# A change to a kernel

A Trainium2 kernel in Tile for eight cores. Each change is traced through the code before it is run; then its result is given, and at the end why.

## The inputs

From the reference program:

~~~python
kernel_name = 'mk_sandwich_d2_jaxref_r8_893c63'
~~~

The reference program's inputs, by name, type and shape, before any split over the cores:

~~~text
L0_attn_x: bfloat16 [4, 512, 256]
L0_attn_A_log: bfloat16 [256, 16]
L0_attn_D: bfloat16 [256]
L0_attn_W_xproj: bfloat16 [96, 256]
L0_attn_W_dt: bfloat16 [256, 64]
L0_attn_b_dt: bfloat16 [256]
L0_ffn_gamma: bfloat16 [256]
L0_ffn_beta: bfloat16 [256]
L0_ffn_weight: bfloat16 [256, 256]
L0_ffn_bias: bfloat16 [256]
L0_ffn_alpha: bfloat16 [256]
L1_attn_W_delta: bfloat16 [256, 128]
L1_attn_W_dt: bfloat16 [128, 256]
L1_attn_b_dt: bfloat16 [256]
L1_attn_W_B: bfloat16 [256, 16]
L1_attn_W_C: bfloat16 [256, 16]
L1_attn_A_log: bfloat16 [256, 16]
L1_attn_D: bfloat16 [256]
L1_ffn_gate_w: bfloat16 [16, 256]
L1_ffn_w1: bfloat16 [16, 176, 256]
L1_ffn_w2: bfloat16 [16, 256, 176]
L1_ffn_w3: bfloat16 [16, 176, 256]
L1_ffn_sw1: bfloat16 [352, 256]
L1_ffn_sw2: bfloat16 [256, 352]
L1_ffn_sw3: bfloat16 [352, 256]
~~~

## The kernel

This version passes the check below.

~~~python
from concourse import mybir
from concourse import replica_groups as rg
from concourse.masks import make_identity
F32 = mybir.dt.float32
BF = mybir.dt.bfloat16
HF = mybir.dt.float16
AF = mybir.ActivationFunctionType
ALU = mybir.AluOpType
ET = mybir.EngineType
EPS = 1e-5
NG = 8
SEG = 130
def input_shard_spec():
    return {}
def kernel(tc, ins, outs):
    nc = tc.nc
    V, S, P, T = nc.vector, nc.scalar, nc.gpsimd, nc.tensor
    out = outs[0]
    with (
        tc.sbuf_pool(name="const", bufs=1) as cst,
        tc.sbuf_pool(name="work", bufs=2) as wk,
        tc.psum_pool(name="big", bufs=2) as pbig,
        tc.psum_pool(name="misc", bufs=2) as pmisc,
        tc.psum_pool(name="acc", bufs=2) as pacc,
        tc.manual_schedule(),
    ):
        st_in = [[cst.tile([128, 32], HF, name=f"sti{l}{c}") for c in range(2)] for l in range(2)]
        st_out = [[cst.tile([128, 32], HF, name=f"sto{l}{c}") for c in range(2)] for l in range(2)]
        og = cst.tile([128, 8, 2, 256], BF, name="og")
        WG = [cst.tile([128, 8, 768], BF, name=f"wg{s}") for s in range(3)]
        shared = [st_in[l][c][:] for l in range(2) for c in range(2)] + [og[:]] + [w[:] for w in WG]
        xs2 = cst.tile([128, 2, 256], BF, name="xs2")
        xs = [xs2[:, c, :] for c in range(2)]
        w1n = cst.tile([128, 3, 256], BF, name="w1n")
        w3n = cst.tile([128, 3, 256], BF, name="w3n")
        w2n = cst.tile([128, 2, 384], BF, name="w2n")
        def arms(engines):
            for arm in tc.SwitchCoreId(engines, n=128):
                yield arm.logical, arm.logical % 8, arm.node_id_4
        S.preload_act_table_set("natural_log_exp_and_others")
        x_in = ins["L0_attn_x"]
        for _, r, _n in arms([ET.SP]):
            b, q = r // 2, r % 2
            nc.sync.dma_start(
                out=xs2[:], in_=x_in[b].rearrange("(c q p) d -> q p c d", c=2, q=2)[q]
            )
        def load(shape, src, name, dt=BF):
            t = cst.tile(shape, dt, name=name)
            nc.sync.dma_start(out=t[:], in_=src)
            return t
        def brow(src, name):
            return load([128, 256], src[:].unsqueeze(0).broadcast_to([128, 256]), name)
        wx = load([96, 256], ins["L0_attn_W_xproj"][:, :], "wx")
        wdt0 = load([128, 2, 64], ins["L0_attn_W_dt"][:, :].rearrange("(k p) r -> p k r", p=128), "wdt0")
        al0 = load([128, 2, 16], ins["L0_attn_A_log"][:, :].rearrange("(k p) n -> p k n", p=128), "al0")
        bd0 = load([1, 256], ins["L0_attn_b_dt"][:].unsqueeze(0), "bd0")
        al1 = load([128, 2, 16], ins["L1_attn_A_log"][:, :].rearrange("(k p) n -> p k n", p=128), "al1")
        D0 = brow(ins["L0_attn_D"], "D0")
        fw = load([128, 2, 256], ins["L0_ffn_weight"][:, :].rearrange("(k p) i -> p k i", p=128), "fw")
        gbr = cst.tile([4, 128], BF, name="gbr")
        nc.sync.dma_start(out=gbr[0:2, :], in_=ins["L0_ffn_gamma"][:].rearrange("(k p) -> k p", p=128))
        nc.sync.dma_start(out=gbr[2:4, :], in_=ins["L0_ffn_beta"][:].rearrange("(k p) -> k p", p=128))
        fbias = load([1, 256], ins["L0_ffn_bias"][:].unsqueeze(0), "fbias")
        alpha = brow(ins["L0_ffn_alpha"], "alpha")
        w1f = ins["L1_ffn_w1"][:, :, :].rearrange("e i d -> (e i) d")
        w3f = ins["L1_ffn_w3"][:, :, :].rearrange("e i d -> (e i) d")
        w2, sw1, sw2, sw3 = ins["L1_ffn_w2"], ins["L1_ffn_sw1"], ins["L1_ffn_sw2"], ins["L1_ffn_sw3"]
        for _, r, _n in arms([ET.SP]):
            j0 = r * 384
            nr = min(384, 2816 - j0)
            ns = nr // 128
            nc.sync.dma_start(out=w1n[:, 0:ns, :], in_=w1f[j0:j0 + nr, :].rearrange("(s p) d -> p s d", p=128))
            nc.sync.dma_start(out=w3n[:, 0:ns, :], in_=w3f[j0:j0 + nr, :].rearrange("(s p) d -> p s d", p=128))
            j = j0
            while j < j0 + nr:
                e = j // 176
                je = min((e + 1) * 176, j0 + nr)
                nc.sync.dma_start(
                    out=w2n[:, :, j - j0:je - j0],
                    in_=w2[e, :, j - e * 176:je - e * 176].rearrange("(k p) i -> p k i", p=128),
                )
                j = je
            if ns < 3:
                ms = (3 - ns) * 128
                nc.sync.dma_start(out=w1n[:, ns:3, :], in_=sw1[0:ms, :].rearrange("(s p) d -> p s d", p=128))
                nc.sync.dma_start(out=w3n[:, ns:3, :], in_=sw3[0:ms, :].rearrange("(s p) d -> p s d", p=128))
                nc.sync.dma_start(out=w2n[:, :, nr:384], in_=sw2[:, 0:ms].rearrange("(k p) i -> p k i", p=128))
        wdel = load([128, 2, 128], ins["L1_attn_W_delta"][:, :].rearrange("(k p) r -> p k r", p=128), "wdel")
        wdt1 = load([128, 256], ins["L1_attn_W_dt"][:, :], "wdt1")
        bd1 = load([1, 256], ins["L1_attn_b_dt"][:].unsqueeze(0), "bd1")
        wbc = cst.tile([128, 2, 32], BF, name="wbc")
        nc.sync.dma_start(out=wbc[:, :, 0:16], in_=ins["L1_attn_W_B"][:, :].rearrange("(k p) n -> p k n", p=128))
        nc.sync.dma_start(out=wbc[:, :, 16:32], in_=ins["L1_attn_W_C"][:, :].rearrange("(k p) n -> p k n", p=128))
        D1 = brow(ins["L1_attn_D"], "D1")
        gw = load([16, 256], ins["L1_ffn_gate_w"][:, :], "gw")
        s1n = load([96, 256], sw1[256:352, :], "s1n")
        s3n = load([96, 256], sw3[256:352, :], "s3n")
        s2n = load([128, 2, 96], sw2[:, 256:352].rearrange("(k p) i -> p k i", p=128), "s2n")
        idf = cst.tile([128, 128], F32, name="idf")
        idh = cst.tile([128, 128], HF, name="idh")
        idb = cst.tile([128, 128], BF, name="idb")
        epst = cst.tile([128, 2], F32, name="epst")
        P.memset(epst[:, 0:1], EPS)
        P.memset(epst[:, 1:2], EPS * EPS)
        make_identity(nc, idb[:])
        P.tensor_copy(idh[:], idb[:])
        P.tensor_copy(idf[:], idb[:])
        ones = cst.tile([1, 128], BF, name="ones")
        P.memset(ones[:], 1.0)
        zrow = cst.tile([1, 256], BF, name="zrow")
        P.memset(zrow[:], 0.0)
        NAA = 5
        aas = [cst.tile([128, NG, SEG], F32, name=f"aa{i}") for i in range(NAA)]
        bbs = [cst.tile([128, NG, SEG], HF, name=f"bb{i}") for i in range(NAA)]
        for i in range(NAA):
            P.memset(aas[i][:, :, 0:2], 0.0)
            P.memset(bbs[i][:, :, 0:1], 0.0)
        for l in range(2):
            for c in range(2):
                P.memset(st_in[l][c][:], 0.0)
        def mps(shape, dt=F32):
            return pmisc.tile(shape, dt, name="mps")
        with tc.collective(replica_groups=[list(range(8))], shared_outs=shared, sems=20) as cc:
            sst = {}
            si = 0
            for l in range(2):
                for c in range(2):
                    for g in range(4):
                        sst[l, c, g] = cc.sems[si]
                        si += 1
            s_out = cc.sems[si:si + 2]
            s_w = cc.sems[si + 2]
            for _, r, _n in arms([ET.Pool]):
                for l in range(2):
                    for c in range(2):
                        for g4 in range(4):
                            if r % 2 == 1 or c == 1:
                                cc.wait_inc(sst[l, c, g4], 16, acquire=[st_in[l][c][:, g4 * 8:(g4 + 1) * 8]])
            selE = cst.tile([16, 16, 176], HF, name="selE")
            def rstd_of(var_ap, scale=1.0, eps=0):
                r = wk.tile([128, 1], F32, name="rstd", bufs=8)
                S.activation(r[:], var_ap, AF.Ln, bias=epst[:, eps:eps + 1], scale=scale)
                S.activation(r[:], r[:], AF.Exp, scale=-0.5)
                return r
            def stats(src):
                st = wk.tile([128, 6], F32, name="st", bufs=8)
                mv = wk.tile([128, 2], F32, name="mv", bufs=8)
                V.bn_stats(st[:], src)
                V.bn_aggr(mv[:], st[:])
                return mv
            def transposed(src16, name):
                ps = mps([128, 2, 128], HF)
                for k in range(2):
                    T.transpose(ps[:, k, :], src16[:, k * 128:(k + 1) * 128], idh[:])
                xT = wk.tile([128, 2, 128], HF, name=name, bufs=4)
                S.copy(xT[:], ps[:])
                return xT
            def neg_exp(al, name):
                a = cst.tile([128, 32], F32, name=name)
                S.activation(a[:], al[:].rearrange("p k n -> p (k n)"), AF.Exp)
                return a
            dg = [cst.tile([128, 32, 128], HF, name=f"dg{l}") for l in range(2)]
            wxT = cst.tile([128, 2, 96], BF, name="wxT")
            wdT0 = cst.tile([64, 256], BF, name="wdT0")
            pres = {}
            def attn_pre(l, c, x):
                first = l == 0 and c == 0
                mv = stats(x)
                rs = rstd_of(mv[:, 1:2])
                yield
                xh = wk.tile([128, 256], HF, name="xh")
                V.tensor_scalar(xh[:], x, mv[:, 0:1], rs[:], ALU.subtract, ALU.mult)
                xT = transposed(xh, "xT")
                yield
                xn = wk.tile([128, 256], F32, name="xn")
                V.tensor_scalar(xn[:], x, mv[:, 0:1], rs[:], ALU.subtract, ALU.mult)
                dx = wk.tile([128, 256], F32, name="dx")
                V.tensor_tensor(dx[:], xn[:], (D0, D1)[l][:], ALU.mult)
                if l == 0:
                    ps = mps([96, 128])
                    for k in range(2):
                        T.matmul(ps[:], wxT[:, k, :], xT[:, k, :], start=(k == 0), stop=(k == 1))
                    pj = wk.tile([96, 128], HF, name="pj")
                    S.copy(pj[:], ps[:])
                    dtp, bc, base = pj[0:64, :], pj[64:96, :], 64
                else:
                    ps = mps([128, 128])
                    for k in range(2):
                        T.matmul(ps[:], wdel[:, k, :], xT[:, k, :], start=(k == 0), stop=(k == 1))
                    dpt = wk.tile([128, 128], HF, name="dpt")
                    S.copy(dpt[:], ps[:])
                    ps2 = mps([32, 128])
                    for k in range(2):
                        T.matmul(ps2[:], wbc[:, k, :], xT[:, k, :], start=(k == 0), stop=(k == 1))
                    bct = wk.tile([32, 128], HF, name="bct")
                    S.copy(bct[:], ps2[:])
                    dtp, bc, base = dpt[:], bct[:], 0
                yield
                wdT = wdT0 if l == 0 else wdt1
                bd = bd0 if l == 0 else bd1
                ps = mps([128, 2, 128])
                for k in range(2):
                    T.matmul(ps[:, k, :], wdT[:, k * 128:(k + 1) * 128], dtp, start=True, stop=False)
                    T.matmul(ps[:, k, :], bd[:, k * 128:(k + 1) * 128], ones[:], start=False, stop=True)
                e = wk.tile([128, 2, 128], F32, name="sp")
                S.activation(e[:], ps[:], AF.Abs)
                S.activation(e[:], e[:], AF.Exp, scale=-1.0)
                S.activation(e[:], e[:], AF.Ln, bias=1.0)
                yield
                BC = [wk.tile([128, 16, 128], HF, name=f"bc{i}") for i in range(2)]
                def bcast(i, g, eng):
                    pb = pbig.tile([128, NG, 128], F32, name="pb")
                    for n in range(NG):
                        row = base + i * 16 + g * NG + n
                        T.matmul(
                            pb[:, n, :], idh[base:base + 32, row:row + 1].broadcast_to([32, 128]), bc,
                            start=True, stop=True,
                        )
                    (V.tensor_copy if eng is V else S.copy)(BC[i][:, g * NG:(g + 1) * NG, :], pb[:])
                if first:
                    bcast(0, 0, V)
                dt = wk.tile([128, 2, 128], HF, name="dt")
                V.scalar_tensor_tensor(dt[:], ps[:], 0.0, e[:], ALU.max, ALU.add)
                u = wk.tile([128, 2, 128], HF, name="u")
                V.tensor_tensor(u[:], dt[:], xT[:], ALU.mult)
                pres[l, c] = p = dict(dx=dx, dt=dt, u=u, B=BC[0], C=BC[1])
                if not first:
                    bcast(0, 0, S)
                p["ready"] = 1
                yield
                bcast(0, 1, S)
                p["ready"] = 4
                yield
                bcast(1, 0, S)
                yield
                bcast(1, 1, S)
                p["c"] = True
            aab, bbb = [None] * 16, [None] * 16
            yps = {}
            STG = [(0, 0), (0, 1), (1, 0), (1, 1)]
            def can_prep(i):
                p = pres.get(STG[i // 4])
                return p is not None and p.get("ready", 0) > min(i % 2, 1)
            def prep(i):
                l, c = STG[i // 4]
                p = pres[l, c]
                k, g = divmod(i % 4, 2)
                aa, bb = aas[i % NAA], bbs[i % NAA]
                pd = pbig.tile([128, NG, 128], F32, name="pb")
                for n in range(NG):
                    T.matmul(pd[:, n, :], dg[l][:, (i % 4) * NG + n, :], p["dt"][:, k, :], start=True, stop=True)
                S.activation(aa[:, :, 2:SEG], pd[:], AF.Exp)
                (V if i < 2 else P).tensor_tensor(
                    bb[:, :, 2:SEG],
                    p["u"][:, k, :].unsqueeze(1).broadcast_to([128, NG, 128]),
                    p["B"][:, g * NG:(g + 1) * NG, :],
                    ALU.mult,
                )
            def scan(i):
                l, c = STG[i // 4]
                g4 = i % 4
                aa, bb = aas[i % NAA], bbs[i % NAA]
                if g4 == 0:
                    yps[l, c] = yp = pacc.tile([128, 256], F32, name="yp")
                    T.matmul(yp[:], zrow[:, 0:128], zrow[:], start=True, stop=False, skip_group_check=True)
                V.tensor_copy(bb[:, :, 1:2], st_in[l][c][:, g4 * 8:(g4 + 1) * 8].unsqueeze(2))
                hh = wk.tile([128, NG, SEG], HF, name="hh")
                V.tensor_tensor_scan(
                    hh[:].rearrange("p n t -> p (n t)"),
                    aa[:].rearrange("p n t -> p (n t)"),
                    bb[:].rearrange("p n t -> p (n t)"),
                    0.0, ALU.mult, ALU.add,
                )
                so = st_out[l][c]
                V.tensor_copy(so[:, g4 * 8:(g4 + 1) * 8].unsqueeze(2), hh[:, :, SEG - 1:SEG])
                for lg, r, node in arms([ET.Pool]):
                    dc = c if r % 2 == 0 else 1
                    if r % 2 == 0 or c == 0:
                        pi = rg.get_cc_xor_peer_info(lg, 1, node_id_4=node)
                        cc.remote_dma(
                            st_in[l][dc][:, g4 * 8:(g4 + 1) * 8], so[:, g4 * 8:(g4 + 1) * 8],
                            remote_sem=sst[l, dc, g4], pid=pi.peer_pid,
                            routing_id=pi.peer_routing_id, dma_engine_mask=pi.peer_dma_mask,
                        )
                return hh
            def readout(i, hh):
                l, c = STG[i // 4]
                k, g = divmod(i % 4, 2)
                yp = yps[l, c]
                hc = wk.tile([128, NG, 128], HF, name="hc")
                V.tensor_tensor(hc[:], hh[:, :, 2:SEG], pres[l, c]["C"][:, g * NG:(g + 1) * NG, :], ALU.mult)
                for n in range(NG):
                    T.matmul(
                        yp[:, k * 128:(k + 1) * 128], hc[:, n, :], idh[:], start=False,
                        stop=(i % 4 == 3 and n == NG - 1), skip_group_check=True,
                    )
            def yout(l, c):
                y = wk.tile([128, 256], F32, name="y")
                V.tensor_tensor(y[:], yps[l, c][:], pres[l, c]["dx"][:], ALU.add)
                return y
            def residual(x, y_ap, name, res, outap=None):
                mv = stats(y_ap)
                rs = rstd_of(mv[:, 1:2])
                yield
                t = wk.tile([128, 256], F32, name="rt")
                V.tensor_scalar(t[:], y_ap, mv[:, 0:1], rs[:], ALU.subtract, ALU.mult)
                if outap is None:
                    xo = wk.tile([128, 256], F32, name=name)
                    V.tensor_tensor(xo[:], t[:], x, ALU.add)
                    res[name] = xo[:]
                else:
                    V.tensor_tensor(outap, t[:], x, ALU.add)
            X = {}
            def ffn(c):
                y = yout(0, c)
                yield from residual(xs[c], y[:], f"x1_{c}", X)
                x = X[f"x1_{c}"]
                mv = stats(x)
                rs = rstd_of(mv[:, 1:2], scale=1.0 + EPS, eps=1)
                yield
                z = wk.tile([128, 256], F32, name="z")
                V.tensor_scalar(z[:], x, mv[:, 0:1], rs[:], ALU.subtract, ALU.mult)
                ps = mps([128, 2, 128])
                for k in range(2):
                    T.transpose(ps[:, k, :], z[:, k * 128:(k + 1) * 128], idf[:])
                aT = wk.tile([128, 2, 128], BF, name="aT")
                for k in range(2):
                    S.activation(aT[:, k, :], ps[:, k, :], AF.Sign, scale=gbf[:, k:k + 1], bias=gbf[:, 2 + k:3 + k])
                yield
                fp = mps([128, 256])
                T.matmul(fp[:], aT[:, 0, :], fwT[:, 0, :], start=True, stop=False)
                T.matmul(fp[:], aT[:, 1, :], fwT[:, 1, :], start=False, stop=False)
                T.matmul(fp[:], ones[:], fbias[:], start=False, stop=True)
                f = wk.tile([128, 256], F32, name="f")
                V.tensor_tensor(f[:], fp[:], alpha[:], ALU.mult)
                yield from residual(x, f[:], f"x2_{c}", X)
                yield from attn_pre(1, c, X[f"x2_{c}"])
            def moe(c):
                last = c == 1
                y = yout(1, c)
                yield from residual(X[f"x2_{c}"], y[:], f"x3_{c}", X)
                x = X[f"x3_{c}"]
                mv = stats(x)
                rs = rstd_of(mv[:, 1:2])
                yield
                xh = wk.tile([128, 256], HF, name="xh")
                V.tensor_scalar(xh[:], x, mv[:, 0:1], rs[:], ALU.subtract, ALU.mult)
                xT = transposed(xh, "xT")
                yield
                gp = mps([128, 16])
                for k in range(2):
                    T.matmul(gp[:], xT[:, k, :], gwT[:, k, :], start=(k == 0), stop=(k == 1))
                order = [r * 3 + s for s in range(3) for r in range(8)] + [24]
                groups = [order[i:i + 4] for i in range(0, 25, 4)]
                acc = pacc.tile([128, 256], F32, name="yp")
                wr = wk.tile([128, 24, 128], BF, name="wr")
                pend = {}
                def up(gi):
                    gr = groups[gi]
                    nb = len(gr)
                    R = 96 if gr[0] == 24 else 128
                    pab = pbig.tile([128, 2, 4, 128], F32, name="pb")
                    for i, j in enumerate(gr):
                        for m in range(2):
                            for k in range(2):
                                if j < 24:
                                    o = m * 256 + k * 128
                                    lh = WG[j % 3][:, j // 3, o:o + 128]
                                else:
                                    lh = sT[:, m, k, :]
                                T.matmul(pab[0:R, m, i, :], lh, xT[:, k, :], start=(k == 0), stop=(k == 1))
                    sl = wk.tile([128, 4, 128], BF, name="sl")
                    S.activation(sl[0:R, 0:nb, :], pab[0:R, 0, 0:nb, :], AF.Silu)
                    hp = wk.tile([128, 4, 128], BF, name="hp")
                    V.tensor_tensor(hp[0:R, 0:nb, :], sl[0:R, 0:nb, :], pab[0:R, 1, 0:nb, :], ALU.mult)
                    pend[gi] = hp
                nd = [0]
                def down(gi):
                    gr = groups[gi]
                    hp = pend.pop(gi)
                    nr = sum(j < 22 for j in gr)
                    src = hp
                    if nr:
                        hw = wk.tile([128, 4, 128], BF, name="hw")
                        (V if last else P).tensor_tensor(
                            hw[:, 0:nr, :], hp[:, 0:nr, :], wr[:, gi * 4:gi * 4 + nr, :], ALU.mult
                        )
                    for i, j in enumerate(gr):
                        if j < 24:
                            src = hw if j < 22 else hp
                            lh, rh = src[:, i, :], WG[j % 3][:, j // 3, 512:768]
                        else:
                            lh, rh = hp[0:96, i, :], s2T[:]
                        T.matmul(acc[:], lh, rh, start=(nd[0] == 0), stop=(nd[0] == 24))
                        nd[0] += 1
                m8 = wk.tile([128, 8], F32, name="m8")
                V.max(m8[:], gp[:])
                nm = wk.tile([128, 1], F32, name="nm")
                V.tensor_scalar(nm[:], m8[:, 0:1], -1.0, None, ALU.mult)
                ex = wk.tile([128, 16], F32, name="ex")
                sm = wk.tile([128, 1], F32, name="sm")
                S.activation(ex[:], gp[:], AF.Exp, bias=nm[:], accum_out=sm[:])
                S.preload_act_table_set("silu_and_others")
                up(0)
                yield
                V.reciprocal(sm[:], sm[:])
                mk = wk.tile([128, 16], F32, name="mk")
                V.tensor_scalar(mk[:], gp[:], m8[:, 1:2], sm[:], ALU.is_ge, ALU.mult)
                w = wk.tile([128, 16], HF, name="w")
                V.tensor_tensor(w[:], ex[:], mk[:], ALU.mult)
                ps = mps([16, 128], HF)
                T.transpose(ps[:], w[:], idh[:])
                wT = wk.tile([16, 128], HF, name="wT")
                S.copy(wT[:], ps[:])
                up(1)
                yield
                sE = selE[:].rearrange("e a b -> e (a b)")
                for j0 in range(0, 24, 8):
                    pw = pbig.tile([128, 8, 128], F32, name="pb")
                    js = [j for j in order[j0:j0 + 8] if j < 22]
                    for i, j in enumerate(js):
                        T.matmul(pw[:, i, :], sE[:, j * 128:(j + 1) * 128], wT[:], start=True, stop=True)
                    S.copy(wr[:, j0:j0 + len(js), :], pw[:, 0:len(js), :])
                    gi = j0 // 4
                    down(gi)
                    yield
                    up(gi + 2)
                    yield
                    down(gi + 1)
                    if gi + 3 < 7:
                        up(gi + 3)
                    yield
                S.preload_act_table_set("natural_log_exp_and_others")
                down(6)
                yield
                yield from residual(x, acc[:], None, X, outap=og[:, 0, c, :])
                for lg, r, node in arms([ET.Pool]):
                    if r:
                        pi = rg.get_cc_xor_peer_info(lg, r, node_id_4=node)
                        cc.remote_dma(
                            og[:, r, c, :], og[:, 0, c, :], remote_sem=s_out[c], pid=pi.peer_pid,
                            routing_id=pi.peer_routing_id, dma_engine_mask=pi.peer_dma_mask,
                        )
                    else:
                        tot = sum(
                            bin(rg.get_cc_xor_peer_info(lg ^ o, o, node_id_4=node).peer_dma_mask).count("1")
                            for o in range(1, 8)
                        )
                        cc.wait_inc(s_out[c], tot, acquire=[og[:, 1:8, c, :]])
                ov = out[:, :, :].rearrange("b (c q p) d -> c q p b d", c=2, q=2)
                iv = og[:].rearrange("p (b q) c d -> c q p b d", q=2)
                for _lg, r, _node in arms([ET.SP]):
                    if r == 0:
                        for q in range(2):
                            nc.sync.dma_start(out=ov[c, q], in_=iv[c, q])
            gbf = cst.tile([128, 4], F32, name="gbf")
            fwT = cst.tile([128, 2, 256], BF, name="fwT")
            gwT = cst.tile([128, 2, 16], BF, name="gwT")
            sT = cst.tile([128, 2, 2, 96], BF, name="sT")
            s2T = cst.tile([96, 256], BF, name="s2T")
            wmy = [cst.tile([128, 768], BF, name=f"wmy{s}") for s in range(3)]
            def ffn_weights():
                ps = mps([128, 4], BF)
                T.transpose(ps[:], gbr[:], idb[0:4, 0:4])
                V.tensor_copy(gbf[:], ps[:])
                sgs = []
                for k in range(2):
                    mv = stats(fw[:, k, :])
                    nmu = wk.tile([128, 1], F32, name="nmu")
                    V.tensor_scalar(nmu[:], mv[:, 0:1], -1.0, None, ALU.mult)
                    sg = wk.tile([128, 256], BF, name="sg")
                    S.activation(sg[:], fw[:, k, :], AF.Sign, bias=nmu[:])
                    sgs.append(sg)
                yield
                for k in range(2):
                    ps = mps([128, 2, 128], BF)
                    for i in range(2):
                        T.transpose(ps[:, i, :], sgs[k][:, i * 128:(i + 1) * 128], idb[:])
                    S.copy(fwT[:, :, k * 128:(k + 1) * 128], ps[:])
                    yield
            wtot = [0]
            def moe_weights(s):
                ps = mps([128, 768], BF)
                for k in range(2):
                    T.transpose(ps[:, k * 128:(k + 1) * 128], w1n[:, s, k * 128:(k + 1) * 128], idb[:])
                    T.transpose(ps[:, 256 + k * 128:256 + (k + 1) * 128], w3n[:, s, k * 128:(k + 1) * 128], idb[:])
                    T.transpose(ps[:, 512 + k * 128:512 + (k + 1) * 128], w2n[:, k, s * 128:(s + 1) * 128], idb[:])
                S.copy(wmy[s][:], ps[:])
            def moe_send(s):
                wtot[0] += cc.remote_dma_broadcast_einops(
                    WG[s][:], wmy[s][:], remote_sem=s_w, repeat="R p f -> S p R f"
                )
                if s == 2:
                    cc.wait_inc(s_w, wtot[0], acquire=[w[:] for w in WG])
            def shared_weights():
                ps = mps([128, 2, 16], BF)
                for k in range(2):
                    T.transpose(ps[:, k, :], gw[:, k * 128:(k + 1) * 128], idb[0:16, 0:16])
                S.copy(gwT[:], ps[:])
                yield
                ps = mps([128, 2, 2, 96], BF)
                for m, sn in enumerate((s1n, s3n)):
                    for k in range(2):
                        T.transpose(ps[:, m, k, :], sn[:, k * 128:(k + 1) * 128], idb[0:96, 0:96])
                S.copy(sT[:], ps[:])
                yield
                ps = mps([96, 256], BF)
                for k in range(2):
                    T.transpose(ps[:, k * 128:(k + 1) * 128], s2n[:, k, :], idb[:])
                S.copy(s2T[:], ps[:])
            ps = mps([128, 2, 96], BF)
            for k in range(2):
                T.transpose(ps[:, k, :], wx[:, k * 128:(k + 1) * 128], idb[0:96, 0:96])
            p0 = attn_pre(0, 0, xs[0])
            next(p0)
            V.tensor_copy(wxT[:], ps[:])
            ps = mps([64, 256], BF)
            for k in range(2):
                T.transpose(ps[:, k * 128:(k + 1) * 128], wdt0[:, k, :], idb[:])
            next(p0)
            V.tensor_copy(wdT0[:], ps[:])
            A0 = neg_exp(al0, "A0")
            def dgs(g):
                for i in range(g * 8, g * 8 + 8):
                    V.tensor_scalar(dg[0][:, i, :], idh[:], A0[:, i:i + 1], -1.0, ALU.mult, ALU.mult)
            next(p0)
            dgs(0)
            next(p0)
            next(p0)
            prep(0)
            A1 = neg_exp(al1, "A1")
            P.tensor_scalar(A1[:], A1[:], -1.0, 1.0, ALU.mult, ALU.mult)
            P.tensor_tensor(
                dg[1][:],
                idh[:].unsqueeze(1).broadcast_to([128, 32, 128]),
                A1[:].unsqueeze(2).broadcast_to([128, 32, 128]),
                ALU.mult,
            )
            next(p0)
            dgs(1)
            prep(1)
            next(p0)
            dgs(2)
            dgs(3)
            def chain(*gens):
                for g in gens:
                    yield from g
            def side0():
                for _ in p0:
                    yield
                yield from attn_pre(0, 1, xs[1])
                yield from ffn_weights()
                P.tensor_copy(selE[:], idh[0:16, 0:16].unsqueeze(2).broadcast_to([16, 16, 176]))
            def side2():
                yield from chain(ffn(1), shared_weights())
            sides = [side0(), ffn(0), side2(), moe(0)]
            steps = [3, 2, 2, 2]
            done = 2
            for i in range(16):
                side = sides[i // 4]
                def adv(n):
                    for _ in range(n):
                        next(side, None)
                def more():
                    global_done = done
                    while global_done < min(16, i + NAA) and can_prep(global_done) and global_done < i + (5 if i >= 11 else 3):
                        prep(global_done)
                        global_done += 1
                    return global_done
                while done <= i:
                    adv(1)
                    done = more()
                if i == 12:
                    done = more()
                    assert done == 16
                hh = scan(i)
                done = more()
                adv(steps[i // 4])
                done = more()
                while "c" not in pres[STG[i // 4]]:
                    adv(1)
                readout(i, hh)
                adv(steps[i // 4])
                done = more()
                if 3 <= i < 6:
                    moe_weights(i - 3)
                if 4 <= i < 7:
                    moe_send(i - 4)
                if i % 4 == 3:
                    for _ in side:
                        pass
            for _ in moe(1):
                pass
~~~

## The check

Each version is built for the chip and then run in the instruction-level simulator with its race detector on. The run must end, and the outputs must be finite and agree with the reference within bounds. A version can fail by a data race, a semaphore race, a deadlock, NaN or inf, wrong values, a read of memory that it has not written, or a refusal by the build. The simulator fills memory that was never written with NaN and refuses most reads of bytes that still belong to an earlier tile. Tile gives a tile its slot at its first write; tiles of one tag take their slots in the order in which the code first writes them, while other ready work may be reordered; a deadlock over slots is found when the kernel is built.

## Change 1, to the kernel above

~~~diff
--- before.py
+++ after.py
@@ -167,11 +167,11 @@
                 first = l == 0 and c == 0
                 mv = stats(x)
                 rs = rstd_of(mv[:, 1:2])
-                yield
+                yield (0.5, 0.9)
                 xh = wk.tile([128, 256], HF, name="xh")
                 V.tensor_scalar(xh[:], x, mv[:, 0:1], rs[:], ALU.subtract, ALU.mult)
                 xT = transposed(xh, "xT")
-                yield
+                yield (0.2, 1.2)
                 xn = wk.tile([128, 256], F32, name="xn")
                 V.tensor_scalar(xn[:], x, mv[:, 0:1], rs[:], ALU.subtract, ALU.mult)
                 dx = wk.tile([128, 256], F32, name="dx")
@@ -195,7 +195,7 @@
                     bct = wk.tile([32, 128], HF, name="bct")
                     S.copy(bct[:], ps2[:])
                     dtp, bc, base = dpt[:], bct[:], 0
-                yield
+                yield (0.5, 0.0)
                 wdT = wdT0 if l == 0 else wdt1
                 bd = bd0 if l == 0 else bd1
                 ps = mps([128, 2, 128])
@@ -206,7 +206,7 @@
                 S.activation(e[:], ps[:], AF.Abs)
                 S.activation(e[:], e[:], AF.Exp, scale=-1.0)
                 S.activation(e[:], e[:], AF.Ln, bias=1.0)
-                yield
+                yield (0.0, 2.6)
                 BC = [wk.tile([128, 16, 128], HF, name=f"bc{i}") for i in range(2)]
                 def bcast(i, g, eng):
                     pb = pbig.tile([128, NG, 128], F32, name="pb")
@@ -227,20 +227,21 @@
                 if not first:
                     bcast(0, 0, S)
                 p["ready"] = 1
-                yield
+                yield (0.5, 0.5)
                 bcast(0, 1, S)
                 p["ready"] = 4
-                yield
+                yield (0.0, 1.0)
                 bcast(1, 0, S)
-                yield
+                p["c0"] = True
+                yield (0.0, 1.0)
                 bcast(1, 1, S)
                 p["c"] = True
-            aab, bbb = [None] * 16, [None] * 16
             yps = {}
             STG = [(0, 0), (0, 1), (1, 0), (1, 1)]
+            ndg = [0]
             def can_prep(i):
                 p = pres.get(STG[i // 4])
-                return p is not None and p.get("ready", 0) > min(i % 2, 1)
+                return p is not None and (i >= 8 or i % 4 < ndg[0]) and p.get("ready", 0) > min(i % 2, 1)
             def prep(i):
                 l, c = STG[i // 4]
                 p = pres[l, c]
@@ -256,6 +257,11 @@
                     p["B"][:, g * NG:(g + 1) * NG, :],
                     ALU.mult,
                 )
+            def state_in(i):
+                l, c = STG[i // 4]
+                V.tensor_copy(
+                    bbs[i % NAA][:, :, 1:2], st_in[l][c][:, (i % 4) * 8:(i % 4 + 1) * 8].unsqueeze(2)
+                )
             def scan(i):
                 l, c = STG[i // 4]
                 g4 = i % 4
@@ -263,7 +269,8 @@
                 if g4 == 0:
                     yps[l, c] = yp = pacc.tile([128, 256], F32, name="yp")
                     T.matmul(yp[:], zrow[:, 0:128], zrow[:], start=True, stop=False, skip_group_check=True)
-                V.tensor_copy(bb[:, :, 1:2], st_in[l][c][:, g4 * 8:(g4 + 1) * 8].unsqueeze(2))
+                if i == 0:
+                    state_in(0)
                 hh = wk.tile([128, NG, SEG], HF, name="hh")
                 V.tensor_tensor_scan(
                     hh[:].rearrange("p n t -> p (n t)"),
@@ -271,6 +278,8 @@
                     bb[:].rearrange("p n t -> p (n t)"),
                     0.0, ALU.mult, ALU.add,
                 )
+                if i % 4 < 3:
+                    state_in(i + 1)
                 so = st_out[l][c]
                 V.tensor_copy(so[:, g4 * 8:(g4 + 1) * 8].unsqueeze(2), hh[:, :, SEG - 1:SEG])
                 for lg, r, node in arms([ET.Pool]):
@@ -301,7 +310,7 @@
             def residual(x, y_ap, name, res, outap=None):
                 mv = stats(y_ap)
                 rs = rstd_of(mv[:, 1:2])
-                yield
+                yield 0.5, 0.9
                 t = wk.tile([128, 256], F32, name="rt")
                 V.tensor_scalar(t[:], y_ap, mv[:, 0:1], rs[:], ALU.subtract, ALU.mult)
                 if outap is None:
@@ -317,7 +326,7 @@
                 x = X[f"x1_{c}"]
                 mv = stats(x)
                 rs = rstd_of(mv[:, 1:2], scale=1.0 + EPS, eps=1)
-                yield
+                yield 1.1, 0.9
                 z = wk.tile([128, 256], F32, name="z")
                 V.tensor_scalar(z[:], x, mv[:, 0:1], rs[:], ALU.subtract, ALU.mult)
                 ps = mps([128, 2, 128])
@@ -326,7 +335,7 @@
                 aT = wk.tile([128, 2, 128], BF, name="aT")
                 for k in range(2):
                     S.activation(aT[:, k, :], ps[:, k, :], AF.Sign, scale=gbf[:, k:k + 1], bias=gbf[:, 2 + k:3 + k])
-                yield
+                yield 0.2, 2.6
                 fp = mps([128, 256])
                 T.matmul(fp[:], aT[:, 0, :], fwT[:, 0, :], start=True, stop=False)
                 T.matmul(fp[:], aT[:, 1, :], fwT[:, 1, :], start=False, stop=False)
@@ -342,11 +351,11 @@
                 x = X[f"x3_{c}"]
                 mv = stats(x)
                 rs = rstd_of(mv[:, 1:2])
-                yield
+                yield 1.1, 0.9
                 xh = wk.tile([128, 256], HF, name="xh")
                 V.tensor_scalar(xh[:], x, mv[:, 0:1], rs[:], ALU.subtract, ALU.mult)
                 xT = transposed(xh, "xT")
-                yield
+                yield 0.2, 1.6
                 gp = mps([128, 16])
                 for k in range(2):
                     T.matmul(gp[:], xT[:, k, :], gwT[:, k, :], start=(k == 0), stop=(k == 1))
@@ -369,23 +378,37 @@
                                 else:
                                     lh = sT[:, m, k, :]
                                 T.matmul(pab[0:R, m, i, :], lh, xT[:, k, :], start=(k == 0), stop=(k == 1))
-                    sl = wk.tile([128, 4, 128], BF, name="sl")
+                    sl = wk.tile([128, 4, 128], BF, name="sl", bufs=3)
                     S.activation(sl[0:R, 0:nb, :], pab[0:R, 0, 0:nb, :], AF.Silu)
-                    hp = wk.tile([128, 4, 128], BF, name="hp")
+                    pend[gi] = sl, pab
+                def mid(gi):
+                    gr = groups[gi]
+                    nb = len(gr)
+                    R = 96 if gr[0] == 24 else 128
+                    sl, pab = pend[gi]
+                    hp = wk.tile([128, 4, 128], BF, name="hp", bufs=3)
                     V.tensor_tensor(hp[0:R, 0:nb, :], sl[0:R, 0:nb, :], pab[0:R, 1, 0:nb, :], ALU.mult)
                     pend[gi] = hp
+                def gate(gi):
+                    js = [j for j in groups[gi] if j < 22]
+                    if js:
+                        pw = mps([128, 4, 128])
+                        for i, j in enumerate(js):
+                            T.matmul(pw[:, i, :], sE[:, j * 128:(j + 1) * 128], wT[:], start=True, stop=True)
+                        S.copy(wr[:, gi * 4:gi * 4 + len(js), :], pw[:, 0:len(js), :])
+                def weigh(gi):
+                    nr = sum(j < 22 for j in groups[gi])
+                    hw = None
+                    if nr:
+                        hw = wk.tile([128, 4, 128], BF, name="hw", bufs=3)
+                        (V if last else P).tensor_tensor(
+                            hw[:, 0:nr, :], pend[gi][:, 0:nr, :], wr[:, gi * 4:gi * 4 + nr, :], ALU.mult
+                        )
+                    pend[gi] = pend[gi], hw
                 nd = [0]
                 def down(gi):
-                    gr = groups[gi]
-                    hp = pend.pop(gi)
-                    nr = sum(j < 22 for j in gr)
-                    src = hp
-                    if nr:
-                        hw = wk.tile([128, 4, 128], BF, name="hw")
-                        (V if last else P).tensor_tensor(
-                            hw[:, 0:nr, :], hp[:, 0:nr, :], wr[:, gi * 4:gi * 4 + nr, :], ALU.mult
-                        )
-                    for i, j in enumerate(gr):
+                    hp, hw = pend.pop(gi)
+                    for i, j in enumerate(groups[gi]):
                         if j < 24:
                             src = hw if j < 22 else hp
                             lh, rh = src[:, i, :], WG[j % 3][:, j // 3, 512:768]
@@ -402,37 +425,30 @@
                 S.activation(ex[:], gp[:], AF.Exp, bias=nm[:], accum_out=sm[:])
                 S.preload_act_table_set("silu_and_others")
                 up(0)
-                yield
+                yield 0.4, 1.0
                 V.reciprocal(sm[:], sm[:])
                 mk = wk.tile([128, 16], F32, name="mk")
                 V.tensor_scalar(mk[:], gp[:], m8[:, 1:2], sm[:], ALU.is_ge, ALU.mult)
                 w = wk.tile([128, 16], HF, name="w")
                 V.tensor_tensor(w[:], ex[:], mk[:], ALU.mult)
+                up(1)
                 ps = mps([16, 128], HF)
                 T.transpose(ps[:], w[:], idh[:])
                 wT = wk.tile([16, 128], HF, name="wT")
                 S.copy(wT[:], ps[:])
-                up(1)
-                yield
                 sE = selE[:].rearrange("e a b -> e (a b)")
-                for j0 in range(0, 24, 8):
-                    pw = pbig.tile([128, 8, 128], F32, name="pb")
-                    js = [j for j in order[j0:j0 + 8] if j < 22]
-                    for i, j in enumerate(js):
-                        T.matmul(pw[:, i, :], sE[:, j * 128:(j + 1) * 128], wT[:], start=True, stop=True)
-                    S.copy(wr[:, j0:j0 + len(js), :], pw[:, 0:len(js), :])
-                    gi = j0 // 4
-                    down(gi)
-                    yield
-                    up(gi + 2)
-                    yield
-                    down(gi + 1)
-                    if gi + 3 < 7:
-                        up(gi + 3)
-                    yield
-                S.preload_act_table_set("natural_log_exp_and_others")
-                down(6)
-                yield
+                gate(0)
+                yield 0.6, 0.8
+                for g in range(7):
+                    mid(g)
+                    if g + 2 < 7:
+                        up(g + 2)
+                    weigh(g)
+                    gate(g + 1) if g < 6 else S.preload_act_table_set("natural_log_exp_and_others")
+                    yield 0.6 + 0.35 * last, 0.4
+                    down(g)
+                    yield 0.0, 0.5
+                yield 0.0, 1.0
                 yield from residual(x, acc[:], None, X, outap=og[:, 0, c, :])
                 for lg, r, node in arms([ET.Pool]):
                     if r:
@@ -471,13 +487,13 @@
                     sg = wk.tile([128, 256], BF, name="sg")
                     S.activation(sg[:], fw[:, k, :], AF.Sign, bias=nmu[:])
                     sgs.append(sg)
-                yield
+                yield 1.5, 1.0
                 for k in range(2):
                     ps = mps([128, 2, 128], BF)
                     for i in range(2):
                         T.transpose(ps[:, i, :], sgs[k][:, i * 128:(i + 1) * 128], idb[:])
                     S.copy(fwT[:, :, k * 128:(k + 1) * 128], ps[:])
-                    yield
+                    yield 0.0, 1.0
             wtot = [0]
             def moe_weights(s):
                 ps = mps([128, 768], BF)
@@ -497,13 +513,13 @@
                 for k in range(2):
                     T.transpose(ps[:, k, :], gw[:, k * 128:(k + 1) * 128], idb[0:16, 0:16])
                 S.copy(gwT[:], ps[:])
-                yield
+                yield 0.0, 3.0
                 ps = mps([128, 2, 2, 96], BF)
                 for m, sn in enumerate((s1n, s3n)):
                     for k in range(2):
                         T.transpose(ps[:, m, k, :], sn[:, k * 128:(k + 1) * 128], idb[0:96, 0:96])
                 S.copy(sT[:], ps[:])
-                yield
+                yield 0.0, 3.0
                 ps = mps([96, 256], BF)
                 for k in range(2):
                     T.transpose(ps[:, k * 128:(k + 1) * 128], s2n[:, k, :], idb[:])
@@ -512,6 +528,7 @@
             for k in range(2):
                 T.transpose(ps[:, k, :], wx[:, k * 128:(k + 1) * 128], idb[0:96, 0:96])
             p0 = attn_pre(0, 0, xs[0])
+            p1 = attn_pre(0, 1, xs[1])
             next(p0)
             V.tensor_copy(wxT[:], ps[:])
             ps = mps([64, 256], BF)
@@ -521,73 +538,97 @@
             V.tensor_copy(wdT0[:], ps[:])
             A0 = neg_exp(al0, "A0")
             def dgs(g):
+                ndg[0] = g + 1
                 for i in range(g * 8, g * 8 + 8):
                     V.tensor_scalar(dg[0][:, i, :], idh[:], A0[:, i:i + 1], -1.0, ALU.mult, ALU.mult)
             next(p0)
             dgs(0)
             next(p0)
+            next(p1)
+            next(p1)
             next(p0)
             prep(0)
             A1 = neg_exp(al1, "A1")
             P.tensor_scalar(A1[:], A1[:], -1.0, 1.0, ALU.mult, ALU.mult)
-            P.tensor_tensor(
-                dg[1][:],
-                idh[:].unsqueeze(1).broadcast_to([128, 32, 128]),
-                A1[:].unsqueeze(2).broadcast_to([128, 32, 128]),
-                ALU.mult,
-            )
+            P.tensor_copy(selE[:], idh[0:16, 0:16].unsqueeze(2).broadcast_to([16, 16, 176]))
+            for h in range(2):
+                P.tensor_tensor(
+                    dg[1][:, h * 16:(h + 1) * 16, :],
+                    idh[:].unsqueeze(1).broadcast_to([128, 16, 128]),
+                    A1[:, h * 16:(h + 1) * 16].unsqueeze(2).broadcast_to([128, 16, 128]),
+                    ALU.mult,
+                )
+            dgs(1)
             next(p0)
-            dgs(1)
             prep(1)
-            next(p0)
-            dgs(2)
-            dgs(3)
-            def chain(*gens):
-                for g in gens:
-                    yield from g
-            def side0():
-                for _ in p0:
-                    yield
-                yield from attn_pre(0, 1, xs[1])
-                yield from ffn_weights()
-                P.tensor_copy(selE[:], idh[0:16, 0:16].unsqueeze(2).broadcast_to([16, 16, 176]))
-            def side2():
-                yield from chain(ffn(1), shared_weights())
-            sides = [side0(), ffn(0), side2(), moe(0)]
-            steps = [3, 2, 2, 2]
+            def start():
+                dgs(2)
+                yield 1.0, 0.0
+                dgs(3)
+                yield 1.0, 0.0
+            clk = [0.0]
+            class Side:
+                def __init__(self, gen):
+                    self.gen, self.at, self.over = gen, clk[0], False
+                def step(self):
+                    clk[0] = max(clk[0], self.at)
+                    got = next(self.gen, None)
+                    if got is None:
+                        self.over = True
+                    else:
+                        clk[0] += got[0]
+                        self.at = clk[0] + got[1]
+            sides = [Side(start()), Side(p0), Side(p1), Side(ffn_weights())]
+            todo = [lambda: Side(ffn(0)), lambda: Side(ffn(1)), lambda: Side(moe(0))]
             done = 2
+            def more(i):
+                global_done = done
+                while global_done < (16 if i >= 11 else min(16, i + 3)) and can_prep(global_done):
+                    prep(global_done)
+                    global_done += 1
+                return global_done
+            def gap():
+                moved = True
+                while moved:
+                    moved = False
+                    for one in sides:
+                        if not one.over and one.at <= clk[0]:
+                            one.step()
+                            moved = True
+                            break
+            def force():
+                live = [one for one in sides if not one.over]
+                min(live, key=lambda one: one.at).step()
             for i in range(16):
-                side = sides[i // 4]
-                def adv(n):
-                    for _ in range(n):
-                        next(side, None)
-                def more():
-                    global_done = done
-                    while global_done < min(16, i + NAA) and can_prep(global_done) and global_done < i + (5 if i >= 11 else 3):
-                        prep(global_done)
-                        global_done += 1
-                    return global_done
+                if i >= 4 and i % 4 == 0:
+                    sides.insert(0, todo[i // 4 - 1]())
+                    sides[0].at = clk[0] + 0.8
+                if i == 9:
+                    sides.append(Side(shared_weights()))
                 while done <= i:
-                    adv(1)
-                    done = more()
+                    force()
+                    done = more(i)
                 if i == 12:
-                    done = more()
+                    done = more(i)
                     assert done == 16
+                if i % 4 == 0 and i:
+                    state_in(i)
                 hh = scan(i)
-                done = more()
-                adv(steps[i // 4])
-                done = more()
-                while "c" not in pres[STG[i // 4]]:
-                    adv(1)
+                clk[0] += 2.5
+                done = more(i)
+                gap()
+                done = more(i)
+                while "c" not in pres[STG[i // 4]] and not (i % 2 == 0 and "c0" in pres[STG[i // 4]]):
+                    force()
                 readout(i, hh)
-                adv(steps[i // 4])
-                done = more()
+                clk[0] += 0.6
+                gap()
+                done = more(i)
                 if 3 <= i < 6:
                     moe_weights(i - 3)
                 if 4 <= i < 7:
                     moe_send(i - 4)
-                if i % 4 == 3:
-                    for _ in side:
-                        pass
+            while not all(one.over for one in sides):
+                force()
             for _ in moe(1):
                 pass
~~~

### Trace

1. The hunks, in order.
   - Bare yields become (cost, delay) pairs in `attn_pre`, `residual`, `ffn`, `moe`, `ffn_weights` and `shared_weights`.
   - `p["c0"]` and `ndg` are new flags, and `can_prep` reads `ndg`.
   - `state_in` moves the copy into column 1 of `bbs[i % 5]` to just after the previous scan.
   - `up`/`down` become `up`, `mid`, `gate`, `weigh`, `down`. `sl`, `hp` and `hw` get 3 buffers, and the gate product moves from tag `pb` to `mps`.
   - `p1` starts earlier, `selE` is written earlier, and `dg[1]` is written in halves.
   - `Side`, `gap`, `force` and `clk` replace `adv`.

2. PSUM space. `pb` is 8·128·4 = 4096 bytes, two banks, times 2 = 4. `mps` is at most 2048 bytes, times 2 = 2 banks. `yp` is 1024 bytes padded to a bank, times 2 = 2. The total is 8. The new `pw = mps([128, 4, 128])` is exactly 2048 bytes. Its matmuls all use start=True on disjoint columns and accumulate nothing, so bits cleared over the bank do no harm (the Trainium skill's PSUM page).

3. SBUF growth is three tiles of 1024 bytes. Constants sum to about 122,700 bytes. `wk` holds about 81,500 bytes of large tiles plus under 2 KiB of small ones. That is about 206,000 against about 208 KiB usable (the Trainium skill's SBUF page), so it fits.

4. The prologue. `p0` takes four steps, `p1` two, then `p0` step 5 sets ready=1 and `prep(0)` follows. `dgs(1)` sets ndg=2, `p0` step 6 sets ready=4, and `prep(1)` reads `dg[0][:, 8:16]`, written just above. At `p1`'s transpose one `mps` slot is held by `p0`'s softplus `ps`, and the other serves `p1`. `wxT` is written before `p1` reaches its projection.

5. Are `gbf` and `fwT` written before `ffn(0)` reads them, now that order hangs on `clk`? By hand:
   - i=0: scan, clk 2.5; start runs `dgs(2)`, `dgs(3)`, clk 4.5; `p0` sets c0; `p1` does projection and softplus; `ffn_weights` writes `gbf`, clk 6.5; `p0` ends. `prep(2)`.
   - i=1: clk 9.6; `prep(3)`, `p1` ready=1, `fwT` k=0; later ready=4.
   - i=2: clk 13.2; `prep(4)`, `p1` c0, `fwT` k=1.
   - i=3: clk 16.3; `p1` and `ffn_weights` end.

   `ffn(0)` is inserted at i=4, so the reads follow the writes.

6. Middle trips. At i=4 to 7 `ffn(0)` reaches its second residual, and `prep(6)` and `prep(7)` are emitted. At i=8, done=8, so `force` alternates `ffn(0)` and `ffn(1)` until `ffn(0)` sets ready=1 near clk 38.5, and `prep(8)` follows. While `ffn(0)` holds its softplus `ps`, `ffn(1)` uses one short `mps` tile, and its `fp` comes after the release. No two generators hold an `mps` tile across a yield at once. At `readout(8)`, `force` runs `ffn(1)` once and then `ffn(0)`, which sets c0.

7. i=9 to 12.
   - `shared_weights` starts at i=9: `gwT` at i=9, `sT` at i=10, `s2T` at i=11.
   - `attn_pre(1,1)` does softplus at i=10, ready=1 at clk 52.9 in i=11, ready=4 at clk 54.0.
   - `more(11)` then emits preps 13 to 15, so `assert done == 16` holds. `prep(15)` takes `aas[0]`, last used by `scan(10)`; slots 1 to 4 belong to 11 to 14. No slot is overwritten early.

8. Can slots of `pb` deadlock? `up(0)` and `up(1)` hold both until `mid(0)`. A `bcast` emitted in that window, followed by a `readout` on VectorE before `mid(0)`, would close a cycle. Following the clock: at i=12 `moe(0)` runs only `yout`, and `ffn(1)` sets c0. At i=13 `ffn(1)` does its last `bcast` and ends. `up(0)` comes at i=15, clk 67.6. All `prep` and `bcast` calls are emitted by then, and `moe(1)` starts only after every side is over. Inside `moe`, `mid(g)` precedes `up(g + 2)`. No cycle.

9. Tag `yp`: `yp(1,1)` at i=12 takes the slot of `yp(0,1)`, read at i=8. `acc` of `moe(0)` takes that of `yp(1,0)`, read by `yout(1,0)` at i=12. `acc` of `moe(1)` follows the final residual of `moe(0)`. The `dx`, `bc0` and `bc1` third tiles come after their first users end. The tag holds.

10. The `moe` pieces. Groups 3 = [13,16,19,22] and 5 = [14,17,20,23] have three entries below 22, a prefix, so `hw[:, i]` is defined where used; 22, 23 and 24 read `hp`. `gate(g+1)` writes `wr` before `weigh(g+1)`. `gate(0)` follows `wT`. GpSimd in `weigh` sees SBUF only. `mid` reads one PSUM input. `up(6)` happens at g=4, so the Silu table is not replaced at g=6 too early, and no Exp from other sides remains. The 25 `down` matmuls run nd from 0 to 24.

11. `state_in(i + 1)` now precedes the copy into `so` for scan i. Does an exchange of the two cores close a ring? Odd `so(0)` needs even `so(1)`, and even needs nothing for c=0. Even `so(4)` needs odd `so(1)`, which needs even `so(2)`. Odd `state_in(5)` needs even `so(5)`, which needs odd `so(2)`. Each dependence reaches an earlier chunk, and at i % 4 == 3 no early copy is made. Acyclic.

12. A harder case: odd `state_in(7)` is emitted before `moe_send(2)`, and even sends `so(7)` after its own `cc.wait_inc(s_w, ...)`. If the first wait stood on Pool just before its reader and the second stood at its call, each would block the other. But the sixteen `sst` waits are called before any `remote_dma`, and the version that passes would hang if waits blocked Pool at their call. So waits take effect at their readers, and that of `s_w` belongs to the `WG` reads at `up(0)`, far after `so(7)`. Odd's `wmy` copy is emitted at i=5, before odd `state_in(7)`, and does not wait for it. A small doubt stays.

13. Bytes of `state_in`: column 1 of `bbs`, disjoint from `prep`'s 2:130 and the zero column 0. The previous reader of slot (i+1) % 5 is scan(i-4), earlier on VectorE and tracked. The values are those the old copy read: the same `st_in` slice, still under the same acquire.

14. Every yield reached by `Side.step` is a pair, so `got[0]` is defined; `moe(1)` is drained by a plain loop. At each `force` in the hand run a live side existed, so `min` has an argument.

15. Forecast. The riskiest new access is the early read of `st_in` in `state_in(7)` against the two waits of step 12; the reader-side placement closes it. The `pb` hazard is closed by `ffn(1)` ending at i=13, before `up(0)` at i=15. No fault was found, so a pass is expected.

Verdict before the run: it passes the check (chance of passing: 85 in 100).

### Result

The version passed the check.

## Why change 1 passed

A near version read memory that it had not written, or went out of bounds:

~~~text
concourse.bass_interp.WorkerFailure: Worker process crashed during simulation: 1 (exit code 1), 2 (exit code 1), 3 (exit code 1), 4 (exit code 1), 5 (exit code 1), 6 (exit code 1), 7 (exit code 1), 8 (exit code 1)
Worker 1 raised RuntimeError: Attempt to read data for sbuf tensor dg0_2551 (id: 58) accessed memory that's uninitialized
(The other workers' errors are in this exception's `raised`, and on stderr.)
~~~

From that version to this one:

~~~diff
--- before.py
+++ after.py
@@ -239,7 +239,8 @@
             yps = {}
             STG = [(0, 0), (0, 1), (1, 0), (1, 1)]
+            ndg = [0]
             def can_prep(i):
                 p = pres.get(STG[i // 4])
-                return p is not None and p.get("ready", 0) > min(i % 2, 1)
+                return p is not None and (i >= 8 or i % 4 < ndg[0]) and p.get("ready", 0) > min(i % 2, 1)
             def prep(i):
                 l, c = STG[i // 4]
@@ -538,4 +539,5 @@
             A0 = neg_exp(al0, "A0")
             def dgs(g):
+                ndg[0] = g + 1
                 for i in range(g * 8, g * 8 + 8):
                     V.tensor_scalar(dg[0][:, i, :], idh[:], A0[:, i:i + 1], -1.0, ALU.mult, ALU.mult)
~~~

Moving `dgs(2)` and `dgs(3)` out of the prologue into the generator `start()` was the weak place. The main loop reaches `done = more(i)` after `scan(0)` before `gap()` first steps that side.

At i = 0, `done` is 2 and the limit is `min(16, i + 3)` = 3, so `prep(2)` is the candidate. `p["ready"]` is already 4. `prep(2)` would read `dg[0][:, 16:24, :]`, while only `dgs(0)` and `dgs(1)` have filled 0:16.

The near version lacks `(i >= 8 or i % 4 < ndg[0])` and `ndg[0] = g + 1`. It emits that read first, and no other read of `dg[0]` comes ahead of its write, so this is the pair behind "sbuf tensor dg0_2551 ... accessed memory that's uninitialized". `prep(3)` comes only in trip 1, after `gap()` has run `dgs(3)`, so it is not the offender.

In this version `ndg[0]` is 2 at that call and 2 < 2 is false. `gap()` then runs `dgs(2)` and `dgs(3)`, `ndg[0]` becomes 4, and the next `more(0)` emits `prep(2)`. In the original kernel the straight calls `dgs(2)` and `dgs(3)` stood before the loop, which protected the same read.

The rule comes from the message and the check: bytes must be written, in the code's order, before most reads of them, this matmul's read of `dg[0]` among them. Tile has no earlier write on which to make that read wait.

On a chip. No chip run of this version is shown, and a pass in the simulator leaves that open.

The trace in hindsight. Step 5 comes nearest to the cause: its run of trip 0 puts `dgs(2)` and `dgs(3)` before `prep(2)`. It does not say that `more(0)` is also called before `gap()` and that only the `ndg` guard refuses `prep(2)` there. Step 4 notes "`dgs(1)` sets ndg=2" but takes it no further, and step 15 names `state_in(7)` as the riskiest access, so the main risk is closed only in passing. Step 12 rested on inferring from the passing kernel that waits act at their readers; the settled rule that `cc.wait_inc` holds no engine by default confirms it. The pass also settles the `pb` slot doubt of step 8.

To carry over. When straight-line writes move into a generator stepped by a scheduler, check every earlier point at which the scheduler may emit their reader, and that its readiness test counts those writes.
